# A change to a kernel

A Trainium2 kernel in raw Bass. Each change is traced through the code before it is run; then its result is given, and at the end why.

## The inputs

The reference program's inputs, by name, type and shape:

~~~text
L0_attn_x: float32 [8, 1024, 256]
L0_attn_A: float32 [256, 16, 16]
L0_attn_Bm: float32 [256, 16]
L0_attn_Cm: float32 [256, 16]
L0_attn_Dm: float32 [256]
L0_attn_ln_w: float32 [256]
L0_attn_ln_b: float32 [256]
L0_attn_W_out: float32 [256, 256]
L0_attn_b_out: float32 [256]
L0_ffn_router_weight: float32 [8, 256]
L0_ffn_correction_bias: float32 [8]
L0_ffn_w_gate: float32 [8, 256, 128]
L0_ffn_w_up: float32 [8, 256, 128]
L0_ffn_w_down: float32 [8, 128, 256]
L0_ffn_sw_gate: float32 [256, 128]
L0_ffn_sw_up: float32 [256, 128]
L0_ffn_sw_down: float32 [128, 256]
L1_attn_w_qkv: float32 [768, 256]
L1_attn_w_o: float32 [256, 256]
L1_ffn_wg: float32 [256, 8]
L1_ffn_w1: float32 [8, 256, 1024]
L1_ffn_b1: float32 [8, 1024]
L1_ffn_w2: float32 [8, 1024, 256]
L1_ffn_b2: float32 [8, 256]
~~~

## The kernel

This version passes the check below. Parts that the changes do not touch are left out, as marked.

~~~python
import concourse.bass as bass
from concourse import mybir
from contextlib import ExitStack
class Steps:
    def __init__(self, eng, sem):
        self.eng, self.sem, self.n, self.trip, self.per, self.base, self.first = eng, sem, 0, None, 0, 0, 0
    def mark(self, ins):
        ins.then_inc(self.sem, 1)
        self.n += 1
    def value(self):
        return self.n if self.trip is None else self.trip * self.per + (self.n - self.first * self.per)
    def settle(self):
# ... lines 13 to 21 left out
def bass_ssm_moe_then_attention_moe(
    nc, x_in, A_in, Bm_in, Cm_in, Dm_in, lnw_in, lnb_in, Wout_in, bout_in, rw_in, cb_in, wg_in, wu_in,
    wd_in, swg_in, swu_in, swd_in, wqkv_in, wo_in, wgate_in, w1_in, b1_in, w2_in, b2_in, out,
):
# ... lines 26 to 29 left out
    P = 128
    NB, S, D = x_in.shape
    TB = S // P
    NT = NB * TB
    N = NB * S
    ST = A_in.shape[1]
    CG = P // ST
    NG = D // CG
    DK = D // P
    E, _, I = wg_in.shape
    H = w1_in.shape[2]
    HK = H // P
    EPS = 1e-5
    ROW = D + 3
    Q0 = 2 * NT + E
    CAP = 2 * N // E
    CT = CAP // P
    TRASH = Q0 * P
    BIG = 3e38
    TR = 4
    x_v = x_in.rearrange("b (t p) d -> b p t d", p=P)
    x_h = x_in.rearrange("b (u t p) d -> (b u) p t d", p=P, t=4)
    o_v = out.rearrange("b (t p) d -> b p t d", p=P)
    o_rows = out.rearrange("b s d -> (b s) d")
# ... lines 54 to 59 stand in the diff
    y_h = yexp[0:2 * N, :].rearrange("(h t p k) d -> h p t k d", p=P, t=4, k=2)
    disp1 = disp[0:E * CAP, :].rearrange("(n t p) c -> n p t c", p=P, t=4)
    NBLK = E * CT // 4
    ctx = ExitStack()
    with ctx:
        def sb(name, shape, dt=f32, c=ctx):
            return c.enter_context(nc.sbuf_tensor(name, shape, dt))
        def pb(name, shape, dt=f32, c=ctx):
            return c.enter_context(nc.psum_tensor(name, shape, dt))
        sems = {}
        def sem(name):
            if name not in sems:
                sems[name] = ctx.enter_context(nc.semaphore(name))
            return sems[name]
        ident = sb("ident", [P, P])
        tri = sb("tri", [P, P], bf16)
        ones_b = sb("ones_b", [P, P], bf16)
        mask8 = sb("mask8", [P, CG])
# ... lines 78 to 88 left out
        gates = sb("gates", [P, NT, 2])
        slot_u = sb("slot_u", [P, NT, 2], u32)
        tile_e = sb("tile_e", [1, Q0], i32)
        pad_u = sb("pad_u", [P, E], u32)
        pad_trash = sb("pad_trash", [P, E])
        ef = sb("ef", [P, Q0])
        vq = sb("vq", [P, Q0])
        tq = sb("tq", [P, Q0])
# ... lines 97 to 108 left out
        gt = ub[:, :, 0:NT]
        godd = ub[:, :, NT:2 * NT]
        QT = 32
        GC = 4
        kev = vb[0:CG, :, 0:P]
        cB.close()
        yb = sb("yb", [P, NT, D])
# ... lines 116 to 125 left out
        xn = sb("xn", [P, NT, ROW], f32, cX)
# ... lines 127 to 129 left out
        sgu = sb("sgu", [P, DK, 2 * I], f32, cX)
# ... lines 131 to 136 left out
        q8 = sb("q8", [P, Q0, E], f32, cW)
        cW.close()
        cW = ExitStack()
        wgu = sb("wgu", [P, E * DK, 2 * I], f32, cW)
# ... lines 141 to 147 left out
        bbd = sb("bbd", [P, NG, CG], f32, cS)
        dcg = sb("dcg", [CG, NG], f32, cS)
        cR = ExitStack()
        xt = sb("xt", [P, 4, 2, DK, P], f32, cR)
        cR.close()
        hs = sb("hs", [P, NG, NB, TB], f32, cS)
        lt = sb("lt", [P, 2 * P], f32, cS)
        cQ = ExitStack()
        rt = [sb(f"rt{i}", [P, NT, E], f32, cQ) for i in range(7)]
        mb = sb("mb", [P, NT, E], bf16, cQ)
        r1 = [sb(f"r1_{i}", [P, NT, 2], f32, cQ) for i in range(6)]
        iq = sb("iq", [P, Q0], f32, cQ)
        iq128 = sb("iq128", [P, Q0], f32, cQ)
        trq = sb("trq", [P, Q0], f32, cQ)
        nvq = sb("nvq", [P, Q0], f32, cQ)
        i64 = sb("i64", [P, NT], f32, cQ)
        se = [sb(f"se{i}", [P, E], f32, cQ) for i in range(6)]
        cQ.close()
        th = sb("th", [P, TR, CG, P], f32, cS)
        vst = sb("vst", [P, 2, P], f32, cS)
        hb = sb("hb", [P, 2, CG, NT], f32, cS)
# ... lines 169 to 177 left out
        esg = sb("esg", [P, 2, I], f32, cM)
        eh = sb("eh", [P, 2, I], f32, cM)
        ehT = sb("ehT", [P, 2, P], f32, cM)
        ey = sb("ey", [P, 2, 4, D], f32, cM)
        xr = sb("xr", [P, 4, D], f32, cM)
        sb("zgap", [P, 640], f32, cM)
        zst = sb("zst", [P, 4, 6], f32, cM)
        zmv = sb("zmv", [P, 4, 2], f32, cM)
        zvar = sb("zvar", [P, 2 * NB, 4], f32, cM)
        zrstd = sb("zrstd", [P, 2 * NB, 4], f32, cM)
        zshift = sb("zshift", [P, 2 * NB, 4], f32, cM)
        cM.close()
# ... lines 190 to 196 stand in the diff
        wg1 = sb("wg1", [P, DK, 32], f32, cE)
        sb("egap", [P, 2 * D + P], f32, cE)
        xsum = sb("xsum", [P, DK, NB, TB // 2], f32, cE)
        xtot = sb("xtot", [P, DK], f32, cE)
        vrep = sb("vrep", [P, DK, P], f32, cE)
        attr = sb("attr", [P, D], f32, cE)
        est = sb("est", [P, 4, 6], f32, cE)
        emv = sb("emv", [P, 4, 2], f32, cE)
        evar = sb("evar", [P, 4], f32, cE)
        erstd = sb("erstd", [P, 4], f32, cE)
        enb = sb("enb", [P, 4], f32, cE)
        lt1 = sb("lt1", [P, P], f32, cE)
        lg1 = sb("lg1", [P, NT, E], f32, cE)
        oh1 = sb("oh1", [P, 2, TB, E], f32, cE)
        qa = sb("qa", [P, 2, TB, E], f32, cE)
        keys = sb("keys", [P, 2, TB], f32, cE)
        tops = sb("tops", [P, 2, TB], f32, cE)
        pos = sb("pos", [P, 2, TB], f32, cE)
        fits = sb("fits", [P, 2, TB], f32, cE)
        place = sb("place", [P, 2, TB], f32, cE)
        firsts = sb("firsts", [P, TB], f32, cE)
        sgn = sb("sgn", [P, 2, TB], f32, cE)
        mb1 = sb("mb1", [P, 2, TB, E], bf16, cE)
        carry = sb("carry", [P, 2, E], f32, cE)
        slot1 = sb("slot1", [P, NT, 2], u32, cE)
        ff = sb("ff", [P, 2, NT], f32, cE)
# ... lines 223 to 228 stand in the diff
        cF = ExitStack()
        cP = ExitStack()
        w1h0, w1l0 = (sb(f"w1{x}0", [P, DK, H], f32r, cP) for x in "hl")
        w2h0, w2l0 = (sb(f"w2{x}0", [P, HK, D], f32r, cP) for x in "hl")
        cP.close()
        cP = ExitStack()
        gap1 = sb("gap1", [P, DK * H], f32, cP)
        w1_raw = sb("w1_raw", [P, DK, H], f32, cP)
        gap2 = sb("gap2", [P, HK * D], f32, cP)
        w2_raw = sb("w2_raw", [P, HK, D], f32, cP)
# ... lines 239 to 249 left out
        b1c = sb("b1c", [P, E, HK], f32, cF)
# ... lines 251 to 253 left out
        bank = [pb(f"bank{i}", [P, 512]) for i in range(8)]
# ... lines 255 to 269 left out
        NH2 = TB // 2
# ... lines 271 to 319 left out
        def _(sp):
            sp.dma_start(bcg[0:NG, :], Bm_in.rearrange("(g l) n -> g (l n)", l=CG)).then_inc(sem("state_in"), 16)
            sp.dma_start(bcg[NG:2 * NG, :], Cm_in.rearrange("(g l) n -> g (l n)", l=CG)).then_inc(sem("state_in"), 16)
            sp.dma_start(cb[:, :], cb_in.partition_broadcast(P)).then_inc(sem("cb_in"), 16)
            with nc.allow_non_contiguous_dma(reason="small"):
                def rows_in(b):
                    if b >= 4:
                        sp.wait_ge(sem("xn_done"), 2 * (b - 3))
                    sp.dma_start(xl(b), x_v[b]).then_inc(sem(f"x_in{b % 4}"), 16)
                for b in range(2):
                    rows_in(b)
                sp.wait_ge(sem("zeroed"), 1)
                for k in range(DK):
                    sp.dma_start(rw[:, k, 0:E], rw_in[:, k * P:(k + 1) * P].rearrange("e p -> p e")).then_inc(sem("rw_in"), 16)
# ... lines 334 to 344 stand in the diff
                sp.dma_start(kpad.rearrange("(a p) c -> p a c", p=P), zeros[:, 0:4 * P].rearrange("p (a c) -> p a c", a=2)).then_inc(sem("kpad_rows"), 16)
                sp.wait_ge(sem("kpad_rows"), 16)
                sp.wait_ge(sem("kernels"), 1)
                sp.dma_start(kpad[:, 0:P].rearrange("(g l) j -> l g j", l=CG), kev[:, :, :]).then_inc(sem("kpad_rows"), 16)
                sp.wait_ge(sem("kpad_rows"), 32)
                sp.wait_ge(sem("routed0"), 3)
                for k, wd in ((0, wg_in), (1, wu_in)):
                    sp.dma_start(wgu[:, :, k * I:(k + 1) * I], wd.rearrange("e (k p) i -> p (e k) i", p=P)).then_inc(sem("wgu_in"), 16)
                toep = bass.AP(kpad.tensor, 0, [[CG * 2 * P, NG], [1, P], [2 * P, CG], [1, P]])
# ... lines 354 to 359 left out
                sp.wait_ge(sem("y_ps"), NG)
                sp.wait_ge(sem("rows_stored"), 1)
                disp0 = disp[0:TRASH, :].rearrange("(u a p) c -> u p a c", p=P, a=4)
                for r in range(2):
                    sp.dma_start(er[:, r, :, :], disp0[r]).then_inc(sem(f"er_in{r}"), 16)
                    if r == 0:
                        sp.dma_start(wdn[:, :, :], wd_in.rearrange("e i d -> i e d")).then_inc(sem("wdn_in"), 16)
                sp.wait_ge(sem("wT_ps"), 3)
                for k, wd in ((0, swg_in), (1, swu_in)):
# ... lines 369 to 374 stand in the diff
                        sp.wait_ge(sem("e_idx"), t * 2 + (r - 1))
                        sp.dma_start(er[:, r, :, :], disp0[ds(t * 2 + r, 1)].rearrange("o p a c -> p (o a) c")).then_inc(sem(f"er_in{r}"), 16)
                        if r == 0:
                            sp.sem_inc(sem("xr_out"), 16)
                            sp.wait_ge(sem("xr_out"), t * 32 - 16)
                            sp.dma_start(xr[:, :, :], x_h[ds(t - 1, 1)].rearrange("o p t d -> p (o t) d")).then_inc(sem("xr_in"), 16)
# ... lines 381 to 386 stand in the diff
                def store(b):
                    sp.wait_ge(sem("att_add"), b + 1)
                    sp.dma_start(o_v[b], yb[:, b * TB:(b + 1) * TB, :]).then_inc(sem("residual_out"), 16)
# ... lines 390 to 404 stand in the diff
                for turn in range(2):
                    sp.wait_ge(sem(f"seconds{turn}"), 16 * placed(NU - 1, turn))
                def rows(n, r, first):
                    if not first:
                        sp.wait_ge(sem("fT_ps"), n - 1)
                        sp.wait_ge(sem("f_idx"), n - 1)
                    sp.dma_start(fr[:, r, :, :], disp1[ds(n, 1)].rearrange("o p t c -> p (o t) c")).then_inc(sem(f"fr_in{r}"), 16)
                rows(0, 0, True)
                rows(1, 1, True)
# ... lines 414 to 417 left out
        def _(pool):
            nc.gpsimd.memset(rw[:, :, :], 0.0).then_inc(sem("zeroed"), 1)
            for j, (ap, v) in enumerate(((ident, 0.0), (tri, 1.0), (ones_b, 1.0), (mask8, 1.0), (half_neg, -0.5), (zeros, 0.0))):
# ... lines 421 to 426 left out
            nc.gpsimd.affine_select(out=ident[:, :], in_=ident[:, :], compare_op=ALU.not_equal, fill=1.0, base=0,
# ... lines 428 to 430 left out
            nc.gpsimd.affine_select(out=mask8[:, :], in_=mask8[:, :], compare_op=ALU.is_ge, fill=0.0, base=0,
                                    pattern=[[-ST, CG]], channel_multiplier=1).then_inc(sem("consts"), 1)
            pool.wait_ge(sem("consts"), 3)
            nc.gpsimd.affine_select(out=mask8[:, :], in_=mask8[:, :], compare_op=ALU.is_gt, fill=0.0, base=ST,
                                    pattern=[[ST, CG]], channel_multiplier=-1).then_inc(sem("consts"), 1)
# ... lines 436 to 439 left out
            nc.gpsimd.iota(xn[:, :, D:D + 1], [[2 * P, NT], [0, 1]], base=0, channel_multiplier=2, **io).then_inc(sem("consts"), 1)
            nc.gpsimd.memset(xn[:, :, D + 2:D + 3], 0.0).then_inc(sem("consts"), 1)
            for b in range(NB):
                pool.wait_ge(sem("ln0_var"), b + 1)
                nc.gpsimd.tensor_tensor(rstd[:, b % 4, :], vare[:, b % 4, :], half_neg[:, :], ALU.pow).then_inc(sem("ln0_rstd"), 1)
            pool.wait_ge(sem("sig0"), NB)
            pool.wait_ge(sem("xn_done"), 2 * NB)
            nc.gpsimd.iota(iq[:, :], [[1, Q0]], base=0, channel_multiplier=0, **io).then_inc(sem("iotas"), 1)
            nc.gpsimd.iota(iq128[:, :], [[P, Q0]], base=0, channel_multiplier=0, **io).then_inc(sem("iotas"), 1)
# ... lines 449 to 454 stand in the diff
            pool.wait_ge(sem("filled0"), 16 * (Q0 // 2 - NT))
            for i in range(NT):
                for k in range(2):
                    nc.gpsimd.indirect_dma_start(disp, bass.IndirectOffsetOnAxis(ap=slot_u[:, i, k:k + 1], axis=0),
                                                 xn[:, i, :], None).then_inc(sem("dispatched0"), 16)
            pool.wait_ge(sem("routed0"), 2)
            for e in range(E):
                nc.gpsimd.indirect_dma_start(disp, bass.IndirectOffsetOnAxis(ap=pad_u[:, e:e + 1], axis=0),
                                             zeros[:, 0:ROW], None).then_inc(sem("dispatched0"), 16)
            pool.wait_ge(sem("dispatched0"), 16 * (2 * NT + E))
# ... lines 465 to 477 left out
            with pool.Fori(1, Q0 // 8) as t:
                results_out(t, True)
            for r in range(2):
                pool.wait_ge(sem(f"e_out{r}"), 64 * (Q0 // 8))
# ... lines 482 to 484 left out
            for k in range(2):
                nc.gpsimd.iota(ff[:, k, :], [[P, NT]], base=TRASH + k * N, channel_multiplier=1, **io).then_inc(sem("consts1"), 1)
# ... lines 487 to 493 left out
            def put1(first, last):
                for s_ in range(first, last):
# ... lines 496 to 502 left out
                    if k == 0 and i == t0 == NT // 2:
                        pool.wait_ge(sem("firsts1"), 16 * i)
                        pool.sem_inc(sem("half_dispatched"), 1)
                    nc.gpsimd.indirect_dma_start(disp, bass.IndirectOffsetOnAxis(ap=slot1[:, i, k:k + 1], axis=0),
                                                 xn[:, i, :], None).then_inc(sem(f"seconds{u % 2}" if k else "firsts1"), 16)
# ... lines 508 to 515 left out
            put1(out, 2 * NT)
            def load_w(k, e, r):
                src = (w1_v, w2_v)[k][ds(e, 1)].rearrange("o p k h -> p (o k) h")
# ... lines 519 to 555 left out
            pool.wait_ge(sem("firsts1"), 16 * NT)
# ... lines 557 to 591 left out
        def _(act):
            with nc.allow_non_contiguous_dma(reason="rows of a state matrix"):
                act.dma_start(a_in, A_in.rearrange("(g l) n m -> (l n) g m", l=CG)).then_inc(sem("state_in"), 16)
            act.wait_ge(sem("consts"), 9)
            for c in range(NG // 8):
                act.wait_ge(sem("at_ps"), c + 1)
                nc.scalar.activation(vb[:, 8 * c:8 * c + 8, P:], bank[3 + c % 2][:, :].rearrange("p (g m) -> p g m", g=8), ACT.Copy).then_inc(sem("at_bd"), 1)
            act.wait_ge(sem("bv_ps"), 2)
            nc.scalar.activation(vb[:, :, P - 1:P], bank[7][:, 2 * NG:3 * NG].unsqueeze(2), ACT.Copy).then_inc(sem("at_bd"), 1)
            def norm0(b, h):
                act.wait_ge(sem("ln0_shift"), b + 1)
                for j in range(h * NH2, (h + 1) * NH2):
                    last = nc.scalar.activation(xn[:, b * TB + j, 0:D], xl(b)[:, j, :], ACT.Identity,
                                                bias=shift0[:, b % 4, j:j + 1], scale=rstd[:, b % 4, j:j + 1])
                last.then_inc(sem("xn_done"), 1)
            def store_turn(b, h):
                n = b * NH2 + h
# ... lines 609 to 614 stand in the diff
                if b:
                    act.wait_ge(sem("lx_ps"), b)
                nc.scalar.activation(lt[:, :], bank[2][:, 0:2 * P], ACT.Copy).then_inc(sem("lt"), 1)
            def scores(b):
                act.wait_ge(sem("lx_ps"), b + 1)
                nc.scalar.activation(rt[0][:, b * TB:(b + 1) * TB, :], bank[7][:, 0:2 * P].rearrange("p (t e) -> p t e", t=TB)[:, :, 0:E],
                                     ACT.Sigmoid).then_inc(sem("sig0"), 1)
            def store_chunk(n):
                lv, g, gr = chunks[n]
                m = 1 << lv
                if n == level(LV - 1)[0][0]:
                    act.wait_ge(sem("v_done"), n)
                    nc.scalar.activation(vv[:, :, m:P], vb[:, :, m:P], ACT.Copy).then_inc(sem("v_half"), 1)
                    nc.scalar.activation(vv[:, :, P:P + 1], bc[:, NG:2 * NG].unsqueeze(2), ACT.Copy).then_inc(sem("v_half"), 1)
# ... lines 629 to 631 left out
                if u_on_act(n):
                    pu = bank[3 + 2 * (n % 2)][:, 0:gr * (m + HT)].rearrange("p (g w) -> p g w", g=gr)
                    nc.scalar.activation(ub[:, g:g + gr, P - 2 * m:P - m], pu[:, :, 0:m], ACT.Copy)
                    nc.scalar.activation(ub[:, g:g + gr, P:], pu[:, :, m:], ACT.Copy)
                nc.scalar.activation(to[:, g:g + gr, P - 2 * m:P - m], ps[:, :, 0:m], ACT.Copy)
                nc.scalar.activation(vb[:, g:g + gr, P:], ps[:, :, m:], ACT.Copy).then_inc(sem("v_done"), 1)
# ... lines 638 to 648 left out
            for c in range(NG // 4):
                act.wait_ge(sem("kp_ps"), c + 1)
                nc.scalar.activation(kev[:, 4 * c:4 * c + 4, :], bank[3 + c % 2][0:CG, :].rearrange("p (g j) -> p g j", g=4), ACT.Copy).then_inc(sem("k_out"), 1)
            for c in range(NG // 4):
                act.wait_ge(sem("kp_ps"), NG // 4 + (c + 1))
                nc.scalar.activation(pt[:, 4 * c:4 * c + 4, :], bank[5 + c % 2][:, :].rearrange("p (g j) -> p g j", g=4), ACT.Copy).then_inc(sem("pt"), 1)
            act.wait_ge(sem("state_made"), 1)
            for c in range(NG // GC):
                act.wait_ge(sem("g_ps"), c + 1)
                odd = bank[3 + c % 4][:, :].rearrange("p (g t o) -> p g t o", g=GC, o=2)[:, :, :, 1]
                nc.scalar.activation(godd[:, GC * c:GC * c + GC, :], odd, ACT.Copy, scale=mask2[:, 1:2]).then_inc(sem("g_odd"), 1)
            act.wait_ge(sem("routed0"), 3)
            def copy_v(g, r):
# ... lines 662 to 664 left out
                nc.scalar.activation(vst[:, r:r + 1, :], vv[:, ds(g, 1), 0:P], ACT.Copy).then_inc(sem("vst"), 1)
            def store_y(g, r):
                act.wait_ge(sem("y_ps"), g + 1)
                act.sem_inc(sem("act_passed"), 1)
                nc.scalar.activation(yb[:, :, ds(g * CG, CG)], view(6 + r, "p (l i) -> p i l", l=CG), ACT.Copy).then_inc(sem("y_done"), 1)
# ... lines 670 to 678 left out
            def expert0(q, r, parts=(0, 1, 2)):
                if 0 in parts:
                    act.wait_ge(sem("eT_ps"), q + 1)
                    if not isinstance(q, int) or q >= 2:
                        act.wait_ge(sem("eg_ps"), q - 1)
                    nc.scalar.activation(eT[:, r, :, :], bank[r][:, 0:DK * P].rearrange("p (k m) -> p k m", k=DK), ACT.Copy).then_inc(sem("eT"), 1)
                if 1 in parts and (not isinstance(q, int) or q >= 1):
# ... lines 686 to 688 left out
                    nc.scalar.activation(esg[:, 1 - r, :], bank[3 - r][:, 0:I], ACT.Silu).then_inc(sem("esg"), 1)
                if 2 in parts and (not isinstance(q, int) or q >= 2):
# ... lines 691 to 693 left out
                    nc.scalar.activation(ehT[:, r, :], bank[4 + r][:, 0:P], ACT.Copy).then_inc(sem("ehT"), 1)
            def z_norm(n, a):
# ... lines 696 to 700 left out
                if a == 3:
                    last.then_inc(sem("z_rows"), 1)
            for q in range(16):
                expert0(q, q % 2)
            with act.Fori(2, Q0 // 8) as t:
                for a in range(8):
                    expert0(t * 8 + a, a % 2)
                    if 2 <= a < 6:
                        z_norm(t - 2, a - 2)
            expert0(Q0, Q0 % 2, (1, 2))
            expert0(Q0 + 1, (Q0 + 1) % 2, (2,))
            for a in range(4):
                z_norm(2 * NB - 1, a)
            def end_norm(n):
                act.wait_ge(sem("x1_shift"), n + 1)
                for a in range(4):
# ... lines 717 to 728 stand in the diff
                    act.wait_ge(sem("o_ps"), n)
                for k in range(DK):
                    nc.scalar.activation(gT4[:, k, :].rearrange("p (a m) -> p a m", a=4), view(k, "p (a m) -> p a m", a=4)[:, :, ::-1], ACT.Gelu,
                                         bias=cols[:, 2 + k:3 + k], scale=cols[:, k:k + 1]).then_inc(sem("gT4"), 1)
            def end_silu(n):
                act.wait_ge(sem("gu4_ps"), n + 1)
                if n:
                    act.wait_ge(sem("hT4"), n)
                nc.scalar.activation(sl4[:, :], bank[2][:, :], ACT.Silu).then_inc(sem("sl4"), 1)
            def end_nT(n, j):
# ... lines 739 to 741 left out
                for k in range(DK):
                    nc.scalar.activation(nT[:, j, k, :], bank[6][:, k * 2 * P:(k + 1) * 2 * P], ACT.Copy,
                                         accum_out=xsum[:, k, n // 2, 2 * (n % 2) + j:2 * (n % 2) + j + 1]).then_inc(sem("nT"), 1)
            def end_lt(n):
# ... lines 746 to 748 left out
                nc.scalar.activation(lt1[:, :], bank[7][:, 0:P], ACT.Copy).then_inc(sem("lt1"), 1)
            def end_lg(n):
                act.wait_ge(sem("lx1_ps"), n + 1)
                nc.scalar.activation(lg1[:, 4 * n:4 * n + 4, :], bank[7][:, 3 * P:4 * P].rearrange("p (t e) -> p t e", t=4)[:, :, 0:E],
                                     ACT.Copy).then_inc(sem("lg1"), 1)
            def end_vrep(b):
                act.wait_ge(sem("xtot"), b + 1)
                if b:
                    act.wait_ge(sem("att_ps"), b)
                nc.scalar.activation(vrep[:, :, :], xtot[:, :].unsqueeze(2).broadcast_to([P, DK, P]), ACT.Copy).then_inc(sem("vrep"), 1)
            def end_attr(b):
                act.wait_ge(sem("att_ps"), b + 1)
# ... lines 761 to 776 stand in the diff
                    end_nT(n - 1, 0)
                if n % 2 and b >= 0:
                    end_attr(b)
                if n:
                    end_nT(n - 1, 1)
                if more:
                    end_gelu(n + 1)
                if n:
                    end_lt(n - 1)
                if more:
                    end_silu(n + 1)
                if n:
                    end_lg(n - 1)
                end_norm(n)
            for j in range(2):
                end_nT(2 * NB - 1, j)
            end_lt(2 * NB - 1)
            end_lg(2 * NB - 1)
# ... lines 795 to 804 stand in the diff
                act.wait_ge(sem("h_ps"), n * HK)
                for k in range(DK):
                    nc.scalar.activation(fTh[:, k, :], bank[k][:, :], ACT.Copy).then_inc(sem("fTh"), 1)
            def gate(n, par):
                act.wait_ge(sem("garg"), n + 1)
                nc.scalar.activation(grow[:, par, :], garg[:, :], ACT.Sigmoid, scale=2.0).then_inc(sem("grow"), 1)
            def hidden(e, n, j):
                m = n * HK + j
                act.wait_ge(sem("h_ps"), m + 1)
                act.wait_ge(sem("h_lo"), m + 1)
                act.sem_inc(sem("act_passed"), 1)
                nc.scalar.activation(hf[:, j % 2, :], bank[2 + j % 2][:, :], ACT.Relu, bias=b1c[:, ds(e, 1), j]).then_inc(sem("hf"), 1)
            act.wait_ge(sem("fT_ps"), 1)
            for k in range(DK):
                nc.scalar.activation(fTh[:, k, :], bank[k][:, :], ACT.Copy).then_inc(sem("fTh"), 1)
# ... lines 820 to 833 left out
        def _(pe):
            pe.wait_ge(sem("consts"), 9)
            def turn(b, h):
                n = b * NH2 + h
                if n >= 2:
                    pe.wait_ge(sem(f"xt_ready{h % 2}"), n // 2)
                pe.wait_ge(sem("xn_done"), 2 * b + h // 2 + 1)
                for a in range(2):
                    for c in range(DK):
                        last = nc.tensor.transpose(bank[h % 2][:, (a * DK + c) * P:(a * DK + c + 1) * P],
                                                   xn[:, b * TB + 2 * h + a, c * P:(c + 1) * P], ident[:, :])
                last.then_inc(sem("tp_ready"), 1)
            def logit(b, h):
                for r in range(2):
                    pe.wait_ge(sem(f"xt_ready{r}"), 2 * b + h + 1)
# ... lines 849 to 852 left out
                for c in range(DK):
                    for j in range(4):
                        last = nc.tensor.matmul(bank[2][j * QT:(j + 1) * QT, h * P:(h + 1) * P], rw[:, c, :],
                                                xt[:, (b * NH2 + 2 * h + j // 2) % 4, j % 2, c, :], start=(c == 0), stop=(c == DK - 1),
                                                tile_position=(0, j * QT), skip_group_check=True)
                last.then_inc(sem("xt_used"), 1)
            def cross(b):
# ... lines 860 to 862 left out
                for h in range(2):
                    last = nc.tensor.transpose(bank[7][:, h * P:(h + 1) * P], lt[:, h * P:(h + 1) * P], ident[:, :])
# ... lines 865 to 882 left out
            nc.tensor.transpose(bank[7][:, 0:2 * NG], bcg[:, :], ident[0:2 * NG, 0:2 * NG]).then_inc(sem("bv_ps"), 1)
            pe.wait_ge(sem("state_made"), 2)
            for c in range(NG // 8):
                if c >= 2:
                    pe.wait_ge(sem("at_bd"), c - 1)
                for g in range(8):
                    for r in halves:
                        last = nc.tensor.matmul(bank[3 + c % 2][r, g * HT:(g + 1) * HT], ub[r, 8 * c + g, P:], ident[r, r], start=True, stop=True,
# ... lines 891 to 915 left out
            for c in range(NG // 4):
                if c >= 2:
                    pe.wait_ge(sem("k_out"), c - 1)
                for g in range(4):
                    gg = 4 * c + g
                    last = nc.tensor.matmul(bank[3 + c % 2][0:CG, g * P:(g + 1) * P], bbd[:, gg, :], vv[:, gg, 1:P + 1], start=True, stop=True)
                last.then_inc(sem("kp_ps"), 1)
            for c in range(NG // 4):
                if c >= 2:
                    pe.wait_ge(sem("pt"), c - 1)
                for g in range(4):
                    last = nc.tensor.transpose(bank[5 + c % 2][:, g * P:(g + 1) * P], ub[:, 4 * c + g, 0:P], ident[:, :])
# ... lines 928 to 931 left out
            for c in range(NG // GC):
                if c >= 4:
                    pe.wait_ge(sem("gt"), c - 3)
                for g in range(GC * c, GC * c + GC):
                    for q in range(P // QT):
                        o = (g - GC * c) * 2 * NT
                        last = nc.tensor.matmul(bank[3 + c % 4][q * QT:(q + 1) * QT, o:o + 2 * NT].rearrange("p (t o) -> p t o", o=2),
                                                pt[:, g, q * QT:(q + 1) * QT], xn[:, :, g * CG + 2 * q:g * CG + 2 * q + 2],
# ... lines 940 to 943 left out
                pe.wait_ge(sem("states"), c + 1)
# ... lines 945 to 949 left out
            def out_pair(u, h2):
                t = u * 2 + h2
                for r in range(2):
# ... lines 953 to 959 left out
                    for l in range(CG):
                        last = nc.tensor.matmul(bank[6 + r][:, l * NT:(l + 1) * NT], th[:, 2 * h2 + r, l, :],
                                                xn[:, :, ds(t * 2 * CG + (r * CG + l), 1)].rearrange("p i o -> p (i o)"),
                                                start=False, stop=(l == CG - 1), skip_group_check=True)
# ... lines 964 to 970 left out
            for j in (2, 0):
                for kd in range(DK):
                    for ko in range(DK):
                        last = nc.tensor.transpose(bank[j][:, kd * D + ko * P:kd * D + (ko + 1) * P],
                                                   raws[j][:, ko, kd * P:(kd + 1) * P], ident[:, :])
# ... lines 976 to 992 left out
            def turn0(q, a, w):
# ... lines 994 to 998 left out
                for k in range(DK):
                    last = nc.tensor.transpose(bank[r][:, k * P:(k + 1) * P], er[:, a // 4, a % 4, k * P:(k + 1) * P], ident[:, :])
                last.then_inc(sem("eT_ps"), 1)
            def up0(q, r, e):
# ... lines 1003 to 1005 left out
                for k in range(DK):
                    w = wgu[:, :, :].rearrange("p (e k) i -> p e (k i)", k=DK)[:, ds(e, 1), k * 2 * I:(k + 1) * 2 * I]
                    last = nc.tensor.matmul(bank[2 + r][:, 0:2 * I], eT[:, r, k, :], w.rearrange("p o i -> p (o i)"),
                                            start=(k == 0), stop=(k == DK - 1))
                last.then_inc(sem("eg_ps"), 1)
            def back0(q, r):
# ... lines 1012 to 1014 left out
                nc.tensor.transpose(bank[4 + r][:, 0:P], eh[:, r, :], ident[:, :]).then_inc(sem("ehT_ps"), 1)
# ... lines 1016 to 1045 left out
            with pe.Fori(1, Q0 // 8 - 1) as t:
                eight(t)
            eight(Q0 // 8 - 1, last=True)
            regs, read_expert, expert_of = expert_registers("last_expert")
            for a in (-3, -2, -1):
                read_expert(Q0 // 8, a)
            up0(Q0 - 1, 1, expert_of(-1))
            back0(Q0 - 2, 0)
            down0(Q0 - 3, 1, expert_of(-3))
            back0(Q0 - 1, 1)
            down0(Q0 - 2, 0, expert_of(-2))
# ... lines 1057 to 1078 stand in the diff
                if n % 2 == 0 and b >= 0:
# ... lines 1080 to 1086 stand in the diff
            def end_out(n):
                pe.wait_ge(sem("gT4"), n * 2 + 2)
                if n:
                    pe.wait_ge(sem("x1_sum"), n)
                for a in range(4):
                    for k in range(DK):
                        nc.tensor.matmul(out_bank(a), gT4[:, k, a * P:(a + 1) * P], woT[:, k, :], start=(k == 0 and a % 2 == 0), stop=False, skip_group_check=True)
            def end_shared(n):
                pe.wait_ge(sem("hT4"), n + 1)
                for a in range(4):
                    last = nc.tensor.matmul(out_bank(a), hT4[:, a * P:(a + 1) * P], sdn[:, :], start=False, stop=True, skip_group_check=True)
                last.then_inc(sem("o_ps"), 1)
            def end_rows(n, j):
# ... lines 1100 to 1102 left out
                for k in range(DK):
                    for a in range(2):
                        last = nc.tensor.transpose(bank[6][:, (2 * k + a) * P:(2 * k + a + 1) * P], xn[:, 4 * n + 2 * j + a, k * P:(k + 1) * P], ident[:, :])
# ... lines 1106 to 1119 left out
            def end_lx(n):
                pe.wait_ge(sem("lt1"), n + 1)
                nc.tensor.transpose(bank[7][:, 3 * P:4 * P], lt1[:, :], ident[:, :]).then_inc(sem("lx1_ps"), 1)
            def end_ranks(u):
                nt = units[u][1]
                pe.wait_ge(sem("mb1"), u + 1)
                rk = bank[7][:, 0:2 * (nt + 1) * E].rearrange("p (k t e) -> p k t e", k=2, e=E)
                nc.tensor.matmul(rk[:, :, 0:nt, :], tri[:, :], mb1[:, :, 0:nt, :], start=True, stop=False, skip_group_check=True)
                for d in range(1, nt + 1):
                    last = nc.tensor.matmul(rk[:, :, d:nt + 1, :], ones_b[:, :], mb1[:, :, 0:nt + 1 - d, :], start=False, stop=(d == nt), skip_group_check=True)
                last.then_inc(sem("rk_ps"), 1)
            def end_att(b):
                pe.wait_ge(sem("vrep"), b + 1)
                for k in range(DK):
                    last = nc.tensor.matmul(bank[3][:, 0:D], vrep[:, k, :], wM[:, k, :], start=(k == 0), stop=(k == DK - 1))
# ... lines 1135 to 1149 stand in the diff
                    end_rows(n - 1, 0)
                end_shared(n)
                if n % 2 and b >= 0:
                    pe.wait_ge(sem("hT4"), n + 1)
                    end_att(b)
                if n:
                    end_rows(n - 1, 1)
                if more:
                    end_zT(n + 1)
                if n:
                    end_logits(n - 1)
                if more:
# ... lines 1162 to 1172 left out
            def turn2(n, r, w):
                pe.wait_ge(sem(f"fr_in{r}"), w)
                pe.wait_ge(sem("fTl"), n * 2 + 2)
                for k in range(DK):
                    for a in range(4):
                        last = nc.tensor.transpose(bank[k][:, a * P:(a + 1) * P], fr[:, r, a, k * P:(k + 1) * P], ident[:, :])
# ... lines 1179 to 1219 left out
        def _(dve):
# ... lines 1221 to 1235 left out
            fb = [P, NG, CG]
# ... lines 1237 to 1268 left out
            def bce(ap):
                return ap.unsqueeze(1).broadcast_to([P, NT, E])
            def bct(ap):
                return ap.unsqueeze(2).broadcast_to([P, NT, E])
# ... lines 1273 to 1284 left out
            def routing():
# ... lines 1286 to 1290 left out
                pair = sc[:, :, :].rearrange("p t (g h k) -> p (t g) h k", g=2, h=H2)
                hi = t2[:, :, :].rearrange("p t (g h k) -> p (t g) h k", g=2, h=H2)
                c.mark(v.tensor_tensor(hi[:, :, :, 0], pair[:, :, :, 0], pair[:, :, :, 1], ALU.max))
                c.run(v.tensor_tensor(hi[:, :, :, 1], pair[:, :, :, 0], pair[:, :, :, 1], ALU.min))
# ... lines 1295 to 1309 left out
                c.run(v.tensor_tensor(t3[:, :, :].rearrange("p t (g k) -> p (t g) k", g=2), sc[:, :, :].rearrange("p t (g k) -> p (t g) k", g=2),
                                      e_[:, :, :].rearrange(fl).unsqueeze(2).broadcast_to([P, 2 * NT, G2]), ALU.mult))
# ... lines 1312 to 1318 left out
                c.run(v.tensor_scalar(xn[:, :, D + 1], key, -1.0, float(E), ALU.mult, ALU.add))
# ... lines 1320 to 1338 left out
                c.run(v.tensor_copy(cnt[:, :], flat(run).rearrange(et, e=E)[:, :, NT - 1]))
# ... lines 1340 to 1343 left out
                c.run(v.tensor_tensor(flat(tot).rearrange(et, e=E), cnt[:, :].unsqueeze(2).broadcast_to([P, E, NT]),
                                      i64[:, :].unsqueeze(1).broadcast_to([P, E, NT]), ALU.is_gt))
# ... lines 1346 to 1394 left out
                qe = [P, Q0, E]
# ... lines 1396 to 1413 left out
                c.run(v.tensor_scalar(vq[:, :], nvq[:, :], part[:, 0:1], None, ALU.is_gt))
                yield
                c.run(v.tensor_tensor(tq[:, :], vq[:, :], trq[:, :], ALU.mult))
                yield
                c.run(v.tensor_tensor(tq[:, :], trq[:, :], tq[:, :], ALU.subtract))
                yield
                dve.sem_inc(sem("routed0"), 1)
            def store_turn(b, h):
                n = b * NH2 + h
# ... lines 1423 to 1428 stand in the diff
                if what == "chunk":
                    if not u_on_act(i):
                        store_chunk(i)
                elif what == "turn" and h % 2:
                    store_turn(i, h)
                elif what == "slots":
                    while not placed:
                        next(steps)
                elif what == "stats":
                    ln_stats(i)
                elif what == "shift":
                    ln_shift(i)
                elif what == "route":
                    for _ in range(i):
                        next(steps, None)
                elif what == "ranks":
                    while not chosen:
                        next(steps)
# ... lines 1447 to 1453 stand in the diff
                even = bank[3 + c % 4][:, :].rearrange("p (g t o) -> p g t o", g=GC, o=2)[:, :, :, 0]
                v.scalar_tensor_tensor(out=gt[:, GC * c:GC * c + GC, :], in0=even, scalar=mask2[:, 0:1], in1=godd[:, GC * c:GC * c + GC, :],
                                       op0=ALU.mult, op1=ALU.add).then_inc(sem("gt"), 1)
            gbt = gt.rearrange("p g (b t) -> p g b t", b=NB)
            dve.wait_ge(sem("gt"), NG // GC)
            dve.wait_ge(sem("states"), 1)
            v.tensor_copy(hs[:, :, :, 1], gbt[:, :, :, 0]).then_inc(sem("states"), 1)
            for c in range(1, TB - 1):
                dve.wait_ge(sem("step_ps"), c)
                v.tensor_tensor(hs[:, :, :, c + 1], bank[5][:, 0:NG * NB].rearrange("p (g b) -> p g b", g=NG), gbt[:, :, :, c], ALU.add).then_inc(sem("states"), 1)
            dve.wait_ge(sem("states"), TB)
            def spread(t):
                for r in range(2):
                    if not isinstance(t, int):
                        dve.wait_ge(sem("y_ps"), t * 2 + (r - 1))
                    sh = [P, CG, NT]
# ... lines 1470 to 1478 left out
            def numbers(u, r, t):
                z.run(v.tensor_tensor(idx[:, :], er[:, r, :, D + 1], ef[:, ds(u * 4, 4)], ALU.is_equal))
                z.run(v.tensor_tensor(idx[:, :], idx[:, :], er[:, r, :, D], ALU.add))
                dve.sem_inc(sem("e_idx"), 1)
# ... lines 1483 to 1485 left out
            def expert0(q, a, t, parts=(0, 1)):
                loop = not isinstance(q, int)
                r = a % 2
                if 0 in parts:
# ... lines 1490 to 1492 left out
                    v.tensor_tensor(eh[:, r, :], bank[2 + r][:, I:2 * I], esg[:, r, :], ALU.mult).then_inc(sem("eh"), 1)
# ... lines 1494 to 1503 left out
            def z_norm(n, a):
                i = ds(n, 1)
                if a == 0:
                    dve.wait_ge(sem("xr_in"), n * 16 + 16)
                    z.run(v.tensor_tensor(xr[:, :, :], xr[:, :, :], xn[:, ds(n * 4, 4), 0:D], ALU.add))
# ... lines 1509 to 1528 left out
            with dve.Fori(1, Q0 // 8) as t:
# ... lines 1530 to 1533 left out
            z.leave(Q0 // 8 - 1)
            for a in range(2):
                expert0(Q0 + a, a, Q0 // 8, (1,))
# ... lines 1537 to 1592 left out
            def end_choose(u):
# ... lines 1594 to 1602 left out
                y.mark(v.tensor_tensor(xn[:, tiles, D + 2], tops[:, 1, 0:nt], tops[:, 0, 0:nt], ALU.subtract))
                y.run(v.tensor_scalar(xn[:, tiles, D + 1], keys[:, 1, 0:nt], -1.0, float(E), ALU.mult, ALU.add))
# ... lines 1605 to 1625 left out
            dve.wait_ge(sem("ey"), Q0)
# ... lines 1627 to 1632 left out
            for n in range(2 * NB):
                more = n + 1 < 2 * NB
# ... lines 1635 to 1641 left out
                if more:
                    end_experts(n + 1, 0)
                shift(n)
                if more and n % 2 and b >= 0:
                    end_attention(b)
                if more:
# ... lines 1648 to 1666 left out
            for k, (hi, lo, raw) in enumerate(((w1h0, w1l0, w1_raw), (w2h0, w2l0, w2_raw))):
# ... lines 1668 to 1735 left out
def kernel(**inputs):
# ... lines 1737 to 1742 left out
    for name in _INS:
        a = _np.ascontiguousarray(inputs[name])
        arrays[f"in_{name}_dram"] = a
        args.append(nc.dram_tensor(f"in_{name}_dram", a.shape, _mybir.dt.from_np(a.dtype), kind="ExternalInput").ap())
    for i, (shape, dtype) in enumerate(_OUTS):
        dt = _mybir.dt.from_np(_np.dtype(dtype))
        args.append(nc.dram_tensor(f"out_{i}_dram", shape, dt, kind="ExternalOutput").ap())
# ... lines 1750 to 1752 left out
~~~

## The check

Each version is built for the chip and then run in the instruction-level simulator with its race detector on. The run must end, and the outputs must be finite and agree with the reference within bounds. A version can fail by a data race, a semaphore race, a deadlock, NaN or inf, wrong values, a read of memory that it has not written, or a refusal by the build. The simulator fills memory that was never written with NaN and refuses most reads of bytes that still belong to an earlier tile.

## Change 1, to the kernel above

~~~diff
--- before.py
+++ after.py
@@ -54,6 +54,7 @@
     w1_v = w1_in.rearrange("e (k p) h -> e p k h", p=P)
     w2_v = w2_in.rearrange("e (k p) d -> e p k d", p=P)
     xres = nc.dram_tensor("x_and_norm", [2 * NB, P, 4, D], f32).ap()
+    xts = nc.dram_tensor("turned_rows", [NT // 2, P, 2, DK, P], f32).ap()
     kpad = nc.dram_tensor("conv_kernels", [D, 2 * P], f32).ap()
     disp = nc.dram_tensor("dispatched", [TRASH + 2 * N, ROW], f32).ap()
     yexp = nc.dram_tensor("expert_rows", [2 * N + Q0 * P, D], f32).ap()
@@ -190,7 +191,7 @@
         cE = ExitStack()
         xg = sb("xg", [P, 2, 4, D], f32, cE)
         pair = sb("pair", [P, 2, DK, 4 * P], f32, cE)
-        xT4, gT4 = pair[:, 0, :, :], pair[:, 1, :, :]
+        gT4 = pair[:, 1, :, :]
         sl4 = sb("sl4", [P, 4 * P], f32, cE)
         hT4 = sb("hT4", [P, 4 * P], f32, cE)
         nT = sb("nT", [P, 2, DK, 2 * P], f32, cE)
@@ -223,6 +224,8 @@
         kf = sb("kf", [P, 2, NT], f32, cE)
         t128 = sb("t128", [P, E, CT], f32, cE)
         c8 = sb("c8", [P, E], f32, cE)
+        sb("xgap", [P, 416], f32, cE)
+        xT4 = (sb("xT4", [P, 4, DK, P], f32, cE), pair[:, 0, :, :].rearrange("p k m -> p (k m)").rearrange("p (a k m) -> p a k m", a=4, k=DK))
         cE.close()
         cE1.close()
         cX.close()
@@ -334,11 +337,19 @@
                 for j, v in enumerate((lnw_in, lnb_in)):
                     sp.dma_start(cols[:, 2 * j:2 * j + 2], v.rearrange("(k p) -> p k", p=P)).then_inc(sem("cols_in"), 16)
                 fill = zeros[:, :].rearrange("p (a c) -> p a c", a=2)
+                def turned_out(b):
+                    for n in range(b * NH2, (b + 1) * NH2):
+                        sp.wait_ge(sem(f"xt_ready{n % 2}"), n // 2 + 1)
+                        sp.dma_start(xts[n], xt[:, n % 4, :, :, :]).then_inc(sem(f"turned{n % 4}"), 16)
                 for b in range(2, NB):
                     rows_in(b)
-                sp.dma_start(dcg[:, :], Dm_in.rearrange("(g l) -> l g", l=CG)).then_inc(sem("dcg_in"), 16)
+                    if b >= 4:
+                        turned_out(b - 4)
+                sp.dma_start(dcg[:, :], Dm_in.rearrange("(g l) -> l g", l=CG)).then_inc(sem("cols_in"), 16)
                 for raw, w in zip(raws, (Wout_in, wqkv_in[2 * D:3 * D, :], wo_in)):
                     sp.dma_start(raw[:, :, :], w.rearrange("(k p) d -> p k d", p=P)).then_inc(sem("wraw_in"), 16)
+                for b in range(NB - 4, NB):
+                    turned_out(b)
                 sp.wait_ge(sem("zeroed"), 2)
                 for j in range(NT, Q0 // 2):
                     sp.dma_start(disp_fill[:, 2 * j:2 * j + 2, :], fill).then_inc(sem("filled0"), 16)
@@ -369,6 +380,12 @@
                     sp.dma_start(sgu[:, :, k * I:(k + 1) * I], wd.rearrange("(k p) i -> p k i", p=P)).then_inc(sem("shared_in"), 16)
                 sp.dma_start(sdn[:, :], swd_in).then_inc(sem("shared_in"), 16)
                 sp.dma_start(bo[:, :], bout_in.partition_broadcast(P)).then_inc(sem("shared_in"), 16)
+                def turned_in(n):
+                    sp.dma_start(xT4[n % 2][:, :, :, :].rearrange("p (h a) k m -> p h (a k m)", h=2),
+                                 xts[2 * n:2 * n + 2].rearrange("h p a k m -> p h (a k m)")).then_inc(sem(f"turned{n % 2}"), 16)
+                for j in range(4):
+                    sp.wait_ge(sem(f"turned{j}"), 16 * (NT // 8))
+                turned_in(0)
                 with sp.Fori(1, Q0 // 8) as t:
                     for r in range(2):
                         sp.wait_ge(sem("eT_ps"), t * 8 + (4 * r - 4))
@@ -381,6 +398,9 @@
                     sp.wait_ge(sem("xr_sum"), t)
                     sp.dma_start(xres[ds(t - 1, 1)].rearrange("o p t d -> p (o t) d"), xr[:, :, :]).then_inc(sem("xr_out"), 16)
                 sp.wait_ge(sem("xr_out"), 2 * 16 * 2 * NB)
+                sp.wait_ge(sem("eT_ps"), Q0)
+                sp.wait_ge(sem("e_idx"), Q0 // 4)
+                turned_in(1)
                 sp.wait_ge(sem("rows_stored"), 2)
                 sp.wait_ge(sem("consts1"), 1)
                 sp.dma_start(wg1[:, :, 0:E], wgate_in.rearrange("(k p) e -> p k e", p=P)).then_inc(sem("wg1_in"), 16)
@@ -390,15 +410,17 @@
                 for n in range(2 * NB):
                     if n >= 2:
                         sp.wait_ge(sem("x1_sum"), n - 1)
+                        sp.wait_ge(sem("gu4_ps"), n - 1)
+                        turned_in(n)
                     sp.dma_start(xg[:, n % 2, :, :], xres[n]).then_inc(sem(f"xg_in{n % 2}"), 16)
                     sp.dma_start(yl[:, n % 2, :, :, :], y_h[n]).then_inc(sem(f"yl_in{n % 2}"), 16)
                     if n >= 6 and n % 2 == 0:
                         store((n - 6) // 2)
                     if n == 13:
                         sp.wait_ge(sem("half_dispatched"), 1)
-                        sp.dma_start(w1_raw[:, :, :], w1_v[0]).then_inc(sem("w1_first"), 16)
-                        sp.dma_start(w2_raw[:, :, :], w2_v[0]).then_inc(sem("w2_first"), 16)
-                        sp.dma_start(b1c[:, :, :], b1_in.rearrange("e (k p) -> p e k", p=P)).then_inc(sem("b1_in"), 16)
+                        sp.dma_start(w1_raw[:, :, :], w1_v[0]).then_inc(sem("first_in"), 16)
+                        sp.dma_start(w2_raw[:, :, :], w2_v[0]).then_inc(sem("first_in"), 16)
+                        sp.dma_start(b1c[:, :, :], b1_in.rearrange("e (k p) -> p e k", p=P)).then_inc(sem("first_in"), 16)
                 for b in range(NB - 3, NB):
                     store(b)
                 sp.wait_ge(sem("firsts1"), 16 * NT)
@@ -449,6 +471,8 @@
             nc.gpsimd.iota(trq[:, :], [[P, Q0]], base=2 * N, channel_multiplier=1, **io).then_inc(sem("iotas"), 1)
             nc.gpsimd.iota(pad_trash[:, :], [[P, E]], base=TRASH, channel_multiplier=1, **io).then_inc(sem("iotas"), 1)
             nc.gpsimd.iota(i64[:, :], [[P, NT]], base=0, channel_multiplier=0, **io).then_inc(sem("iotas"), 1)
+            for j in range(4):
+                pool.wait_ge(sem(f"turned{j}"), 16 * (NT // 8))
             nc.gpsimd.memset(hs[:, :, :, 0], 0.0).then_inc(sem("states"), 1)
             pool.wait_ge(sem("routed0"), 1)
             pool.wait_ge(sem("xn_done"), 2 * NB)
@@ -609,6 +633,7 @@
                 act.wait_ge(sem("tp_ready"), n + 1)
                 if n >= 4:
                     act.wait_ge(sem("xt_used"), n // 2 - 1)
+                    act.wait_ge(sem(f"turned{n % 4}"), 16 * (n // 4))
                 nc.scalar.activation(xt[:, n % 4, :, :, :], view(0, "p (a c m) -> p a c m", a=2, c=DK), ACT.Copy).then_inc(sem("xt_ready0"), 1)
             def store_logits(b):
                 act.wait_ge(sem("xt_used"), 2 * b + 2)
@@ -717,12 +742,6 @@
                     last = nc.scalar.activation(xn[:, n * 4 + a, 0:D], yb[:, n * 4 + a, :], ACT.Identity, bias=enb[:, a:a + 1], scale=erstd[:, a:a + 1])
                     if a % 2:
                         last.then_inc(sem("n1"), 1)
-            def end_xT(n):
-                act.wait_ge(sem("xT_ps"), n + 1)
-                if n:
-                    act.wait_ge(sem("gu4_ps"), n)
-                for k in range(DK):
-                    nc.scalar.activation(xT4[:, k, :], bank[k][:, :], ACT.Copy).then_inc(sem("xT4"), 1)
             def end_gelu(n):
                 act.wait_ge(sem("zT_ps"), n + 1)
                 if n:
@@ -761,16 +780,13 @@
                 if b:
                     act.wait_ge(sem("att_add"), b)
                 nc.scalar.activation(attr[:, :], bank[3][:, 0:D], ACT.Copy).then_inc(sem("attr"), 1)
-            act.wait_ge(sem("cols_in"), 32)
+            act.wait_ge(sem("cols_in"), 48)
             act.wait_ge(sem("ey_ps"), Q0)
-            end_xT(0)
             end_gelu(0)
             end_silu(0)
             for n in range(2 * NB):
                 more = n + 1 < 2 * NB
                 b = (n - 3) // 2
-                if more:
-                    end_xT(n + 1)
                 if n % 2 and b >= 0:
                     end_vrep(b)
                 if n:
@@ -795,10 +811,10 @@
             end_vrep(NB - 1)
             end_attr(NB - 1)
             for hi, raw, k in ((w1h0, w1_raw, 1), (w2h0, w2_raw, 2)):
-                act.wait_ge(sem(f"w{k}_first"), 16)
+                act.wait_ge(sem("first_in"), 48)
                 nc.scalar.activation(hi[:, :, :], raw[:, :, :], ACT.Copy).then_inc(sem("w_high"), 1)
             act.sem_inc(sem("hf"), 2)
-            act.wait_ge(sem("b1_in"), 16)
+            act.wait_ge(sem("first_in"), 48)
             nc.scalar.activation(warm[:, :], part[:, :], ACT.Sigmoid)
             def high(n):
                 act.wait_ge(sem("fT_ps"), n + 1)
@@ -1057,22 +1073,16 @@
             down0(Q0 - 1, 1, expert_of(-1))
             for reg in regs:
                 pe.free_register(reg)
-            def end_xT(n):
+            def end_zT(n):
+                pe.wait_ge(sem("z_rows"), n + 1)
                 if n:
                     pe.wait_ge(sem("gT4"), n * 2)
-                for k in range(DK):
-                    for a in range(4):
-                        last = nc.tensor.transpose(bank[k][:, a * P:(a + 1) * P], xn[:, n * 4 + a, k * P:(k + 1) * P], ident[:, :])
-                last.then_inc(sem("xT_ps"), 1)
-            def end_zT(n):
-                pe.wait_ge(sem("z_rows"), n + 1)
-                pe.wait_ge(sem("xT4"), n * 2 + 2)
                 for k in range(DK):
                     for a in range(4):
                         last = nc.tensor.transpose(bank[k][:, a * P:(a + 1) * P], yb[:, n * 4 + a, k * P:(k + 1) * P], ident[:, :])
                 last.then_inc(sem("zT_ps"), 1)
             def end_gu(n):
-                pe.wait_ge(sem("xT4"), n * 2 + 2)
+                pe.wait_ge(sem(f"turned{n % 2}"), 16 * (NT // 8 + n // 2 + 1))
                 if n:
                     pe.wait_ge(sem("hT4"), n)
                 b = (n - 4) // 2
@@ -1080,7 +1090,7 @@
                     pe.wait_ge(sem("attr"), b + 1)
                 for j in range(2):
                     for k in range(DK):
-                        last = nc.tensor.matmul(bank[2 + j][:, :], sgu[:, k, j * I:(j + 1) * I], xT4[:, k, :], start=(k == 0), stop=(k == DK - 1))
+                        last = nc.tensor.matmul(bank[2 + j][:, :].rearrange("p (a m) -> p a m", a=4), sgu[:, k, j * I:(j + 1) * I], xT4[n % 2][:, :, k, :], start=(k == 0), stop=(k == DK - 1))
                 last.then_inc(sem("gu4_ps"), 1)
             def out_bank(a):
                 return bank[4 + a // 2][:, (a % 2) * D:(a % 2 + 1) * D]
@@ -1135,15 +1145,12 @@
                 last.then_inc(sem("att_ps"), 1)
             pe.wait_ge(sem("shared_in"), 64)
             pe.wait_ge(sem("ey"), Q0)
-            end_xT(0)
             end_zT(0)
             end_gu(0)
             for n in range(2 * NB):
                 more = n + 1 < 2 * NB
                 b = (n - 3) // 2
                 end_out(n)
-                if more:
-                    end_xT(n + 1)
                 for u in ending(n - 2):
                     end_ranks(u)
                 if n:
@@ -1423,6 +1430,7 @@
                 dve.wait_ge(sem("tp_ready"), n + 1)
                 if n >= 4:
                     dve.wait_ge(sem("xt_used"), n // 2 - 1)
+                    dve.wait_ge(sem(f"turned{n % 4}"), 16 * (n // 4))
                 v.tensor_copy(xt[:, n % 4, :, :, :], view(1, "p (a c m) -> p a c m", a=2, c=DK)).then_inc(sem("xt_ready1"), 1)
             steps = routing()
             for what, i, h in plan:
@@ -1447,7 +1455,7 @@
             for _ in steps:
                 pass
             dve.wait_ge(sem("k_out"), NG // 4)
-            dve.wait_ge(sem("dcg_in"), 16)
+            dve.wait_ge(sem("cols_in"), 48)
             v.tensor_tensor(kev[:, :, P - 1], kev[:, :, P - 1], dcg[:, :], ALU.add).then_inc(sem("kernels"), 1)
             for c in range(NG // GC):
                 dve.wait_ge(sem("g_odd"), c + 1)
~~~

### Trace

**1. The diff, hunk by hunk.**
- DRAM `xts` `[NT//2,P,2,DK,P]` is added.
- `xT4` leaves `pair[:,0]` alone and becomes a pair of buffers. One is a new tile behind `xgap`; the other is a view of `pair[:,0]`.
- SP gains `turned_out`, on semaphores `turned0..3`. `dcg` moves to `cols_in`.
- SP gains `turned_in(0)` before the expert loop, `turned_in(1)` after it, and `turned_in(n)` in the end loop. The three first-weight loads share `first_in`.
- Pool waits on all `turned{j}` before the `hs` memset.
- ACT and DVE `store_turn` wait on `turned{n % 4}`.
- ACT and PE lose `end_xT`. `end_zT` and `end_gu` get new waits, and the `end_gu` matmul has new operand shapes.
- Waits on `cols_in` become 48; waits on `first_in` are 48.

**2. Sizes.** `TB` must be 8, since `x_h` gives `2*NB` blocks of four tiles. The input `[8, 1024, 256]` gives NB=8, and the stores at n=6..14 plus `NB-3..NB-1` agree. So NT=64, NH2=4, and there are 32 turns. The z loop (`t-2` up to 14, then 15) gives Q0//8=17, so Q0=136 and E=8. Each `turned{j}` gets 8 stores of 16, which is 128 = `16*(NT//8)`.

**3. Can two `turned_out` DMAs share one semaphore in flight?** Turn 0 is stored on `xt_ready0>=1`. Turn 4 needs `xt_ready0>=3`, and ACT wrote slot 0 again only after `turned0>=16`. So store 4 follows the landing of store 0. For a middle turn, n=17 waits `turned1>=64`, which is exactly stores 1, 5, 9 and 13. The last on `turned0`, n=28, waits `turned0>=112`. The Trainium skill's DMA page warns that two in-flight DMAs on one semaphore mix their counts; here the slot wait keeps one per semaphore. The same wait closes the overwrite of `xt`.

**4. Does SP deadlock in the input phase?** `rows_in(4)` waits `xn_done>=2`, then `turned_out(0)` waits for turns 0..3. Those need no `turned` value. Turns 4..7 need stores 0..3, already issued. `turned_out(1)` follows `rows_in(5)`, whose wait is `xn_done>=4`. A cycle would arise if norm 5 preceded turn 2 on ACT, or stats 5 preceded turn 3 on DVE; the list `plan` is left out. Of the norms, the turns of block b themselves wait only for `xn_done` of block b. The late blocks need nothing that SP issues after them in the printed lines.

**5. Memory under `xt`.** `cR` closes, and `hs` takes its place. `lt` was live together with `xt`, so it lies past it. The first `hs` writer is the Pool memset, now behind all four waits at 128. DVE writes `hs` after `states>=1`. The readers of `xt` by DMA are therefore done. Can later `turned_in` increments meet Pool's wait? SP issues `turned_in(0)` only after seeing 128 on each, so they cannot.

**6. DRAM order and shape.** `turned_in(0)` follows the four waits at 128, so every `xts` row has landed. Turn n holds tiles 2n and 2n+1 as `[p,a,c,m]`. `xts[2n:2n+2]` gives tiles 4n..4n+3 in `[P,2,512]`. The destination view `p (h a) k m -> p h (a k m)` is also `[P,2,512]`, in both buffers. The values are the transposes of `xn[:, :, 0:D]`; the first printed line that rewrites those columns is `end_norm`. The removed `end_xT` read the same values.

**7. Space for `xT4[0]`.** It is written while the expert buffers live. The printed `cE` tiles sum to 9088 floats with 32-byte rounding (xg 2048, pair 2048, sl4 and hT4 1024, nT 1024, wg1 64, egap 640, the rest about 2240). With `xgap` the tile starts near 9504. For `cM`, the printed tiles from `esg` to `zshift` sum to 256+256+256+2048+1024+640+224 = 4704. `er` is 2072, `wdn` would be 2048 and `eT` 512, for about 9340 if those three are all that is hidden. The order and base in lines 169 to 177 are left out; the printed sizes allow the new tile to lie past `cM`. The SBUF total cannot be formed; growth is 5760 bytes per partition in one scope.

**8. `xT4[1]` over live bytes?** `turned_in(1)` comes before `rows_stored>=2`. It waits `eT_ps>=136` and `e_idx>=34`, which are the two readers of `er`. If `wdn` (2048 floats) leads `cM`, `pair[:,0]` is floats 2048..3071, and `er` is 2048..4119, so it falls wholly inside `er`. If `er` led, `wdn` would be touched while live. The deciding lines are left out, so no fault is shown. The counts are reachable: `eT_ps` gets one per q, and `e_idx` gets two per t over 17 values, consistent with SP's `t*2+(r-1)`.

**9. End loop waits.** `end_gu(0)` waits `turned0>=144`, met by `turned_in(0)`. n=1 waits `turned1>=144`. n=2 waits `turned0>=160`. n=15 waits `turned1>=256`, and eight loads on top of 128 give 256. Reload n waits `gu4_ps>=n-1`, so the matmuls of n-2 are done and had themselves waited for the previous load. One load per semaphore is in flight.

**10. Removed waits.** `end_xT` on PE carried `gT4>=2n`, now in `end_zT`; it protects banks 0 and 1 from the GELU reads of n-1. The `xT4` wait guarded ACT's drain of those banks, and that drain is gone. For n=0, `ey>=Q0` covers the last `eT` copy. ACT's `gu4_ps` wait protected `xT4`; SP has it now. `gT4` keeps its `o_ps` wait. Banks 2 and 3 keep `hT4` and `attr`. Bank 7 ranks follow `mb1`, which is derived from `lg1`, after ACT's reads.

**11. Does SP stall the end loop?** PE iteration 13 needs `turned_in(14)`, behind `half_dispatched` at n=13. That flag needs the unit starting at tile 32, blocks 8 and 9, whose ranks run about iteration 11. `store(4)` waits for attention of batch 4, run at n=11. `turned_in(n+1)` needs `x1_sum>=n`, and `end_out(n)` already waits for that.

**12. Matmul legality.** Output `[P,4,128]` is one full 2 KiB bank. The moving operand is `[P,4,128]` with step 256 floats, so 512 columns. The partition comes from dim 0 alone.

**13. Merged semaphores.** `cols_in` totals 48 and both printed waiters use 48. `first_in` totals 48; both ACT sites wait for all. The DVE low-part lines are left out and unchanged; the printed ACT `w_high` follows the loads. No printed line still waits on a removed name.

**14. Weighing.** No printed line gives a fault. The riskiest access is `turned_in(1)` into `pair[:,0]`, closed by `sp.wait_ge(sem("e_idx"), Q0 // 4)` with `eT_ps` at Q0, provided the bytes under it are `er`. Next is `turned_in(0)` into the tile after `xgap`. If either placement were wrong, a data race would be the result. The forecast is a pass.

Verdict before the run: it passes the check (chance of passing: 80 in 100).

### Result

The version passed the check. It also gave the right result on a Trainium2 chip.

## Why change 1 passed

A near version failed with a data race:

~~~text
RaceCondition: Single-core race (core 0)
WRITE(hs) without proper synchronization with prior op READ(xt) that updates turned0 to 128, but this WRITE only waited on turned0 >= 112. The prior op is SDMA packets on HWDGE queue of SP (qSPDynamicHW) engines 0,1,2,3,4,5,6,7,8,9,10,11,12,13,14,15 (#47 on engine 0).
Prior Instruction I-133 :  SP DMACopy wait:S[xt_ready0]>=15 out=[dt.float32@turned_rows_set+1835008:[[512, 128], [1, 512]]] in=[dt.float32@xt_set:[[2048, 128], [1, 512]]] queue=qSPDynamicHW mode=Copy oob_is_err=True cce_op=AluOpType.bypass single_packet=False ant_dge_precooked=True  update:S[turned0]+=16
[cut]
~~~

From that version to this one:

~~~diff
--- before.py
+++ after.py
@@ -472,4 +472,6 @@
             nc.gpsimd.iota(pad_trash[:, :], [[P, E]], base=TRASH, channel_multiplier=1, **io).then_inc(sem("iotas"), 1)
             nc.gpsimd.iota(i64[:, :], [[P, NT]], base=0, channel_multiplier=0, **io).then_inc(sem("iotas"), 1)
+            for j in range(4):
+                pool.wait_ge(sem(f"turned{j}"), 16 * (NT // 8))
             nc.gpsimd.memset(hs[:, :, :, 0], 0.0).then_inc(sem("states"), 1)
             pool.wait_ge(sem("routed0"), 1)
~~~

The easiest break is the reuse of the bytes of `xt`. `cR.close()` frees them and `hs` is allocated there, while SP now reads `xt` by DMA for `turned_out`. Slot reuse is covered in `store_turn` by `act.wait_ge(sem(f"turned{n % 4}"), 16 * (n // 4))` and its DVE twin. Those waits cover only the store made four turns earlier: turn 28 waits for 112. Nothing in `store_turn` covers the last four stores.

The Pool loop `pool.wait_ge(sem(f"turned{j}"), 16 * (NT // 8))` does, with 128 on each of four semaphores, before `nc.gpsimd.memset(hs[:, :, :, 0], 0.0)`. DVE's writes of `hs` follow through `states`.

The near version lacks exactly that loop. Its message names WRITE(hs) against READ(xt), with 112 waited where 128 was needed. The reading DMA waits `xt_ready0>=15` and writes at element offset 1835008 = 28 × 65536, so it is turn 28. In the kernel before the change no DMA read `xt`; its readers were matmuls counted by `xt_used`.

The deciding rule is in the message: the overwrite must be ordered after the completion of the reading DMA, here by waiting for the value that this DMA brings. The Trainium skill's DMA page agrees that only the full increment shows a transfer finished. The near version on a chip: not run.

The trace in hindsight. The forecast was right. Step 5 decided it: it put `hs` in the place of `xt` and closed the overwrite with Pool's four waits at 128, the very lines the near version lacks. Step 3 correctly gave 112 as the wait of turn 28. Steps 7 and 8 rested on a guessed order of `er`, `wdn` and `eT` in left-out lines; the pass shows that the detector found no conflict in either `xT4` buffer. Step 11 took the units and their timing from left-out lines; the run ended, so SP did not stall there. Step 4 left `plan` open, and no deadlock appeared in the input phase.

To carry over. When a change adds a DMA that reads a rotating buffer whose bytes a later tile reuses, check that the later tile's first write waits for the last store from every slot. The in-loop slot waits stop one round short.
